# Decoder layer: top-k self-attention, cross-attention and a gated feed-forward

A Trainium2 kernel in raw Bass, and a series of changes to it. Each change is traced through the code, then its result is given.

The kernel runs five hand-written engine programs (sync, gpsimd, scalar, tensor, vector) that are ordered only by semaphores with explicit counts. It goes over the 16 batches twice: the `s_window` functions do top-k self-attention and leave the result in `x1_all` and `x1T_all`, and the `x_window` functions then do cross-attention and the feed-forward part. In the second pass queries and keys are split into high and low parts, and `stack_k` and `stack_q` copy them by DMA into the stacked operands `ks` and `qst`, so that one matmul adds the three partial products of a head. Row 96 of `qst` carries the negated maximum and row 96 of `ks` holds ones. Many buffers that cross engines exist twice, chosen by batch parity, and transfers and instructions add to semaphores whose running totals the consumers wait for.

## The inputs

The reference program's inputs, by name, type and shape:

~~~text
x: float32 [16, 100, 256]
ctx_1024: float32 [16, 361, 256]
L0_attn_Wq: float32 [256, 256]
L0_attn_bq: float32 [256]
L0_attn_Wk: float32 [256, 256]
L0_attn_bk: float32 [256]
L0_attn_Wv: float32 [256, 256]
L0_attn_bv: float32 [256]
L0_attn_Wo: float32 [256, 256]
L0_attn_bo: float32 [256]
L0_attn_Wd: float32 [64, 64]
L0_attn_bd: float32 [64]
L0_attn_Wg: float32 [64, 256]
L0_attn_bg: float32 [64]
L0_attn_Wgp: float32 [256, 64]
L0_attn_bgp: float32 [256]
L0_xattn_Wq: float32 [256, 256]
L0_xattn_bq: float32 [256]
L0_xattn_Wkv: float32 [256, 512]
L0_xattn_bkv: float32 [512]
L0_xattn_Wout: float32 [256, 256]
L0_xattn_bout: float32 [256]
L0_ffn_W_r: float32 [256, 256]
L0_ffn_W_k: float32 [256, 256]
L0_ffn_W_v: float32 [256, 256]
L0_ffn_mu_r: float32 [256]
L0_ffn_mu_k: float32 [256]
~~~

## The kernel

This version passes the check below. Parts that the changes do not touch are left out, as marked.

~~~python
import concourse.bass as bass
from concourse import mybir
from contextlib import ExitStack
F32 = mybir.dt.float32
F32R = mybir.dt.float32r
ACT = mybir.ActivationFunctionType
ALU = mybir.AluOpType
AX = mybir.AxisListType
B, S, D, SC = 16, 100, 256, 361
P = 128
C = D // P
SCP = SC + 1
H1, DH1 = 8, 32
HC1 = P // DH1
TOPK = max(int(S * 0.1), 1)
GATE = H1 * H1
H2, DH2 = 16, 16
NG = H2 // 2
KC = [(0, 128), (128, 128), (256, SC - 256)]
VW = 32
STACK = 3 * C
EPS = 1e-5
SCALE1 = float(DH1) ** -0.5
SCALE2 = float(DH2) ** -0.5
QSW = NG * 2 * S + 56
UNITS = 6
NPT = 3
SLOTS = 6
W_NAMES = ["q1", "k1", "v1", "o1", "q2", "k2", "v2", "o2", "r", "k", "v"]
VEC = {n: i for i, n in enumerate(
    ["bq1_0", "bq1_1", "bk1_0", "bk1_1", "bq2_0", "bq2_1", "bk2_0", "bk2_1",
     "mur_0", "mur_1", "muk_0", "muk_1", "bgp_0", "bgp_1", "bd", "bg"])}
NVEC = len(VEC)
ROWS = ["bv1", "bo1", "bv2", "bo2"]
def decoder_layer(nc, x, xT, ctxT, wpack, vecs, rows, wd, wg, wgp, consts, out):
    es = ExitStack()
    with es:
        def sb(name, shape, dt=F32):
            return es.enter_context(nc.sbuf_tensor(name, shape, dt))
        def sem(name):
            return es.enter_context(nc.semaphore(name))
        def two(make, name, *a):
            return [make(f"{name}{i}", *a) for i in range(2)]
        bank = [es.enter_context(nc.psum_tensor(f"bank{i}", [P, 512], F32)) for i in range(8)]
        w = sb("w", [P, len(W_NAMES), C, D])
        W = {n: w[:, i] for i, n in enumerate(W_NAMES)}
# ... lines 47 to 49 left out
        wgp_sb = sb("wgp_sb", [GATE, D])
        cst = sb("cst", [P, P + HC1 + 2])
        ident = cst[:, 0:P]
        quad_mask = cst[:, P:P + HC1]
        pair_mask = cst[:, P + HC1:P + HC1 + 2]
        row_sb = sb("row_sb", [1, 4 * D])
        ones_row = sb("ones_row", [1, P])
        rowb = sb("rowb", [P, 4, D])
        ROW = {n: rowb[:, i] for i, n in enumerate(ROWS)}
        mhalf = sb("mhalf", [P, 1])
        wkh, wkl, wvh, wvl = (sb(n, [P, C, D], F32R) for n in ("wkh", "wkl", "wvh", "wvl"))
        def v(name):
            return vec[:, VEC[name]:VEC[name] + 1]
# ... lines 63 to 189 left out
        N_W = 7
        def carry(eng):
            eng.sem_inc(carried, 1)
        block = es.enter_context(nc.Block())
        @block.sync
        def _(sp):
# ... lines 196 to 203 left out
            def load_x(b, par, reused):
                if reused:
                    sp.wait_ge(xbo_ok, b - 1)
                    carry(sp)
                sp.dma_start(xin[par][:], x[bass.ds(b, 1)].rearrange("a s d -> (a s) d")).then_inc(x_in[par], 16)
            load_x(0, 0, False)
            load_x(1, 1, False)
            sp.dma_start(ctxf[0][:], ctxT[0]).then_inc(ctx_in[0], 16)
            sp.dma_start(ctxf[1][:], ctxT[1]).then_inc(ctx_in[1], 16)
            with sp.Fori(0, (B - 2) // 2) as i:
                for par in range(2):
                    load_x(2 * i + 2 + par, par, True)
            def stack_k(b, par, free):
                if free:
                    sp.wait_ge(pv_ok, 2 * UNITS * (b - 1))
                    carry(sp)
                for c in range(C):
                    sp.wait_ge(kl_ok, C * b + c + 1)
                    carry(sp)
                    for copy, src in enumerate((kh, kh, kl)):
                        sp.dma_start(ks[par][32 * copy:32 * copy + 32, 4 * c:4 * c + 4, :].bitcast(F32),
                                     src[:, c, :].bitcast(F32)).then_inc(ks_in[par], 16)
            def stack_q(b, par, free):
                if free:
                    sp.wait_ge(pv_ok, 2 * UNITS * (b - 1))
                    carry(sp)
                sp.wait_ge(ql_ok, b + 1)
                carry(sp)
                qv = qst[par][:, 0:NG * 2 * S].bitcast(F32).rearrange("p (c j q) -> p c j q", c=C, j=4)
                for c in range(C):
                    for copy, src in enumerate((qh, ql, qh)):
                        sp.dma_start(qv[32 * copy:32 * copy + 32, c],
                                     src[:, c].bitcast(F32).rearrange("p t q -> p (t q)")).then_inc(qs_in[par], 16)
            def max_row(b, par, half):
                sp.wait_ge(mrow_ok, 2 * b + half + 1)
                carry(sp)
                sp.dma_start(qst[par][96:97, half * 8 * S:(half + 1) * 8 * S].bitcast(F32)
                             .rearrange("p (h q) -> p h q", h=8), mrow[half][:].bitcast(F32)).then_inc(m_in[half], 16)
            def store(b, par):
                sp.wait_ge(ln3, 4 * (b + 1))
                carry(sp)
                sp.dma_start(out[bass.ds(b, 1)].rearrange("a s d -> (a s) d"), x3[par][:]).then_inc(out_done[par], 16)
            def load_ctx(b, par):
                sp.wait_ge(ctxl_ok, b - 1)
                carry(sp)
                sp.dma_start(ctxf[par][:], ctxT[bass.ds(b, 1)].rearrange("a p c s -> (a p) c s")
                             ).then_inc(ctx_in[par], 16)
            def window(b, par, prev2=True, nxt=True, nxt3=True):
                reused = not (isinstance(b, int) and b == 0)
                max_row(b, par, 0)
                if nxt:
                    stack_k(b + 1, 1 - par, reused)
                if prev2:
                    store(b - 2, par)
                if nxt:
                    stack_q(b + 1, 1 - par, reused)
                max_row(b, par, 1)
                if nxt3:
                    load_ctx(b + 3, 1 - par)
            sp.wait_ge(zeroed, 2)
            stack_k(0, 0, False)
            stack_q(0, 0, False)
            load_ctx(2, 0)
            window(0, 0, prev2=False)
            window(1, 1, prev2=False)
            with sp.Fori(0, (B - 6) // 2) as i:
                for k in range(2):
                    window(2 * i + 2 + k, k)
            window(B - 4, 0)
            window(B - 3, 1, nxt3=False)
            window(B - 2, 0, nxt3=False)
            window(B - 1, 1, nxt=False, nxt3=False)
            store(B - 2, 0)
            store(B - 1, 1)
            sp.wait_ge(out_done[0], 16 * B // 2)
            sp.wait_ge(out_done[1], 16 * B // 2)
        @block.gpsimd
        def _(pool):
            pool.memset(ones_row[:], 1.0).then_inc(ones_ok, 1)
            pool.memset(mhalf[:], -0.5)
            def fetch_x(b, par, first):
                if first:
                    pool.wait_ge(xT_in, 16)
                else:
                    pool.wait_ge(v_ps, b - 1)
                pool.tensor_copy(xTb[par][:], xT_all[:, :, bass.ds(b * S, S)]).then_inc(xTb_ok, 1)
            def prepare_x(b, par, first):
                pool.wait_ge(x_in[par], 16 * (b // 2) + 16 if isinstance(b, int) else 8 * (b - par) + 16)
                if not first:
                    pool.wait_ge(ln1, 4 * (b - 2) + 1)
                pool.wait_ge(rows_ok, 2)
                pool.tensor_tensor(xbo[par][:], xin[par][:], ROW["bo1"][0:S], ALU.add).then_inc(xbo_ok, 1)
                if not first:
                    pool.wait_ge(mix_ok, b - 1)
                pool.wait_ge(gate_ok, C)
                pool.tensor_copy(gb[par][:], gate_all[:, :, bass.ds(b, 1)].rearrange("p c a -> p (c a)")
                                 ).then_inc(gb_ok, 1)
            def spread_keys(b, first):
                pool.wait_ge(qk_sb, 2 * C * (b + 1))
                if not first:
                    pool.wait_ge(s_ps, b)
                for c in range(C):
                    last = pool.tensor_tensor(kbd[:, c], kt[:, c:c + 1, :].broadcast_to([P, HC1, S]),
                                              quad_mask.rearrange("p (j a) -> p j a", a=1).broadcast_to([P, HC1, S]),
                                              ALU.mult)
                last.then_inc(kbd_ok, 1)
            def inv_std(n, ln, at, ve_s, rstd_s):
                pool.wait_ge(ln, at)
                carry(pool)
                pool.tensor_scalar(ve[:], mv[:, 1:2], EPS, None, ALU.add).then_inc(ve_s, 1)
                pool.wait_ge(ve_s, n + 1)
                pool.tensor_tensor(rstd[:], ve[:], mhalf[0:S], ALU.pow).then_inc(rstd_s, 1)
            def normalise(b, par):
                pool.wait_ge(rden1_ok, b + 1)
                pool.tensor_tensor(p1[par][:], p1[par][:],
                                   rden1[par][:].rearrange("p (h a) -> p h a", a=1).broadcast_to([S, H1, S]),
                                   ALU.mult).then_inc(pn_ok, 1)
            def s_window(b, par, prev=True, nxt=True):
                if nxt:
                    spread_keys(b + 1, False)
                if prev:
                    inv_std(b - 1, ln1, 4 * (b - 1) + 3, ve1, rstd1)
                normalise(b, par)
                if nxt:
                    prepare_x(b + 1, 1 - par, isinstance(b, int) and b == 0)
            fetch_x(0, 0, True)
            fetch_x(1, 1, True)
            prepare_x(0, 0, True)
            spread_keys(0, True)
            def s_full(b, par):
                s_window(b, par)
                fetch_x(b + 2, par, False)
            s_window(0, 0, prev=False)
            fetch_x(2, 0, False)
            with pool.Fori(0, (B - 4) // 2) as i:
                for k in range(2):
                    s_full(2 * i + 1 + k, (1 + k) % 2)
            s_full(B - 3, 1)
            s_window(B - 2, 0)
            s_window(B - 1, 1, nxt=False)
            inv_std(B - 1, ln1, 4 * (B - 1) + 3, ve1, rstd1)
            def ctx_low(b, par, first):
                pool.wait_ge(ctxh_ok, b + 1)
                pool.tensor_tensor(ctxl[:], ctxf[par][:], ctxh[:].bitcast(F32), ALU.subtract).then_inc(ctxl_ok, 1)
            def q_split(b, first):
                pool.wait_ge(qf_ok, b + 1)
                if not first:
                    pool.wait_ge(ql_ok, b)
                    pool.wait_ge(qh_ok, b)
                for c in range(C):
                    last = pool.tensor_tensor(qm[:, c], qf[:, c:c + 1, :].broadcast_to([P, 2, S]),
                                              pair_mask.rearrange("p (t a) -> p t a", a=1).broadcast_to([P, 2, S]),
                                              ALU.mult)
                last.then_inc(qm_ok, 1)
                pool.wait_ge(qm_ok, b + 1)
                pool.wait_ge(qh_ok, b + 1)
                pool.tensor_tensor(ql[:], qm[:], qh[:].bitcast(F32), ALU.subtract).then_inc(ql_ok, 1)
            def residual2(b, first):
                if not first:
                    pool.wait_ge(ln2, 4 * (b - 1) + 1)
                pool.tensor_tensor(xres[:], x1_all[:, bass.ds(b * D, D)], ROW["bo2"][0:S], ALU.add
                                   ).then_inc(xres_ok, 1)
            def x_window(b, par, prev=True, prev2=True, nxt=True, nxt2=True):
                if prev2:
                    n = b - 2
                    pool.wait_ge(x2T_ok, n + 1)
                    pool.wait_ge(xrk_ok, n) if not (isinstance(b, int) and b == 2) else None
                    pool.tensor_tensor(dx[:], x2T[:, :, 1:1 + S], x2T[:, :, 0:S], ALU.subtract).then_inc(dx_ok, 1)
                    pool.wait_ge(kr_ok, n + 1)
                    pool.tensor_tensor(ka[:], kr[:], kr[:], ALU.mult).then_inc(ka_ok, 1)
                    inv_std(n, ln3, 4 * n + 3, ve3, rstd3)
                if nxt:
                    q_split(b + 1, False)
# ... lines 377 to 381 left out
            def x_tail(n):
                pool.wait_ge(x2T_ok, n + 1)
                pool.wait_ge(xrk_ok, n)
                pool.tensor_tensor(dx[:], x2T[:, :, 1:1 + S], x2T[:, :, 0:S], ALU.subtract).then_inc(dx_ok, 1)
                pool.wait_ge(kr_ok, n + 1)
                pool.tensor_tensor(ka[:], kr[:], kr[:], ALU.mult).then_inc(ka_ok, 1)
                inv_std(n, ln3, 4 * n + 3, ve3, rstd3)
            pool.wait_ge(ln1, 4 * B)
            ctx_low(0, 0, True)
            q_split(0, True)
# ... lines 392 to 406 left out
        def _(act):
# ... lines 408 to 430 left out
            def evac_scores(b, par, first):
                for c in range(C):
                    act.wait_ge(s_ps, b + 1)
                    if not first:
                        act.wait_ge(p1_ok, b - 1)
                    act.activation(s_sb[par][:, HC1 * c:HC1 * c + HC1].rearrange("p h k -> p (h k)"),
                                   b_s[c][0:S, 0:HC1 * S], ACT.Copy).then_inc(s_ok, 1)
            def exps1(b, par, heads, first):
                act.wait_ge(negm_ok, b + 1)
                if not first:
                    act.wait_ge(p1_ok, b)
                for h in heads:
                    act.activation(e1[:, h], s_sb[par][:, h], ACT.Exp, bias=negm1[:, h:h + 1], scale=SCALE1
                                   ).then_inc(e1_ok, 1)
            def evac_pT(b, k, first):
                act.wait_ge(pT_ps, 2 * b + k + 1)
                if not first:
                    act.wait_ge(aT_ps, b)
                act.activation(pT1[:, HC1 * k:HC1 * k + HC1].rearrange("p h k -> p (h k)"),
                               b_pT[0:S, 0:HC1 * S], ACT.Copy).then_inc(pT_sb, 1)
            def evac_aT(b, first):
                act.wait_ge(aT_ps, b + 1)
                if not first:
                    act.wait_ge(mix_ok, b)
                act.activation(aT[:].rearrange("p c q -> p (c q)"), b_aT[:, 0:C * S], ACT.Copy).then_inc(aT_sb, 1)
            def evac_x1T(b):
                act.wait_ge(x1T_ps, b + 1)
                act.activation(x1T_all[:, :, bass.ds(b * S, S)], b_aT[:, 0:C * S].rearrange("p (c q) -> p c q", c=C),
                               ACT.Copy).then_inc(x1T_sb, 1)
            def s_window(b, par, prev=True, prev_first=False, nxt=True, first=False):
                if prev:
                    evac_pT(b - 1, 0, prev_first)
                    evac_pT(b - 1, 1, prev_first)
                exps1(b, par, range(H1), first)
                if nxt:
                    evac_qk(b + 1, False)
                if prev:
                    evac_aT(b - 1, prev_first)
                if nxt:
                    evac_scores(b + 1, 1 - par, isinstance(b, int) and b == 0)
                if prev:
                    evac_x1T(b - 1)
            evac_qk(0, True)
            evac_scores(0, 0, True)
            s_window(0, 0, prev=False, first=True)
            s_window(1, 1, prev_first=True)
            with act.Fori(0, (B - 4) // 2) as i:
                for k in range(2):
                    s_window(2 * i + 2 + k, k)
            s_window(B - 2, 0)
            s_window(B - 1, 1, nxt=False)
            evac_pT(B - 1, 0, False)
            evac_pT(B - 1, 1, False)
            evac_aT(B - 1, False)
            evac_x1T(B - 1)
            def k_high(b, par_prev, c, first):
                act.wait_ge(k_ps, C * b + c + 1)
                if not first and c == 0:
                    act.wait_ge(ks_in[par_prev], 16 * STACK * stacked(b - 1))
                act.activation(kh[:, c], b_m[c][:, 0:SCP], ACT.Identity, bias=v(f"bk2_{c}")).then_inc(kh_ok, 1)
            def stacked(b):
                return b // 2 + 1 if isinstance(b, int) else b // 2 + 1
            def q_full(b, first):
                act.wait_ge(q_ps, b + 1)
                if not first:
                    act.wait_ge(qm_ok, b)
                for c in range(C):
                    last = act.activation(qf[:, c], b_m[1][:, c * S:(c + 1) * S], ACT.Identity, bias=v(f"bq2_{c}"))
                last.then_inc(qf_ok, 1)
            def exp2(b, u, no_slot_wait=False):
                n = 2 * UNITS * b + u
                rows_n = KC[u % 3][1]
                act.wait_ge(t_ps, n + 1)
                if not no_slot_wait:
                    act.wait_ge(pv_ok, n - SLOTS + 1)
                act.activation(pe2[0:rows_n, u % SLOTS],
                               b_t[u % NPT][0:rows_n].rearrange("p (g q) -> p g q", g=2)[:, :, 0:2 * S],
                               ACT.Exp, scale=SCALE2).then_inc(exp_ok, 1)
            def neg_max(b, half, first):
                act.wait_ge(mT_ps, 2 * b + half + 1)
                if not first:
                    act.wait_ge(m_in[half], 16 * b)
                act.activation(mrow[half][:], b_m[0][0:8, 0:S], ACT.Copy, scale=-1.0).then_inc(mrow_ok, 1)
            def out_T(b, first):
                act.wait_ge(pv_ok, 2 * UNITS * (b + 1))
                if not first:
                    act.wait_ge(ot_ps, b)
                act.activation(oT[:].rearrange("p h q -> p (h q)"), b_o[:, 0:4 * S], ACT.Copy).then_inc(oT_ok, 1)
            def att_T(b, first):
                act.wait_ge(at_ps, b + 1)
                if not first:
                    act.wait_ge(y2_ps, b)
                act.activation(attT[:].rearrange("p c q -> p (c q)"), b_m[0][:, 0:C * S], ACT.Copy).then_inc(attT_ok, 1)
            def ffn_T(n, first):
                act.wait_ge(x2T_ps, n + 1)
                if first:
                    act.wait_ge(zeroed, 1)
                else:
                    act.wait_ge(xrk_ok, n)
                act.activation(x2T[:, :, 1:1 + S], b_m[0][:, 0:C * S].rearrange("p (c q) -> p c q", c=C),
                               ACT.Copy).then_inc(x2T_ok, 1)
            def ffn_rk(n, first):
                act.wait_ge(r_ps, n + 1)
                if not first:
                    act.wait_ge(sg_ok, n)
                act.activation(th[:], b_m[1][0:S, 0:D], ACT.Tanh, scale=0.5).then_inc(th_ok, 1)
                act.wait_ge(kf_ps, n + 1)
                if not first:
                    act.wait_ge(ka_ok, n)
                act.activation(kr[:].rearrange("p c q -> p (c q)"), b_m[0][:, 0:C * S], ACT.Relu).then_inc(kr_ok, 1)
            def x_window(b, par, prev=True, prev2=True, nxt=True):
                small = isinstance(b, int)
                if nxt:
# ... lines 544 to 589 left out
        def _(pe):
# ... lines 591 to 622 left out
            def scores(b, par, first):
                pe.wait_ge(qk_sb, 2 * C * (b + 1))
                pe.wait_ge(kbd_ok, b + 1)
                if not first:
                    pe.wait_ge(s_ok, 2 * b)
                for c in range(C):
                    last = pe.matmul(b_s[c][0:S, 0:HC1 * S], qs[:, c], kbd[:, c].rearrange("p h k -> p (h k)"),
                                     start=True, stop=True)
                last.then_inc(s_ps, 1)
            def turn_probs(b, par, k, first):
                pe.wait_ge(pn_ok, b + 1)
                if not first:
                    pe.wait_ge(pT_sb, 2 * b + k)
                for h in range(HC1 * k, HC1 * k + HC1):
                    last = pe.transpose(b_pT[0:S, (h % HC1) * S:(h % HC1 + 1) * S], p1[par][:, h], ident[0:S, 0:S])
                last.then_inc(pT_ps, 1)
# ... lines 639 to 648 left out
            def distil(b, first):
                pe.wait_ge(aT_sb, b + 1)
                if not first:
                    pe.wait_ge(dmix_ok, b)
                pe.matmul(b_d[:, 0:C * S], wd_sb[:], aT[:].rearrange("p c q -> p (c q)"), start=True, stop=True
                          ).then_inc(d_ps, 1)
            def out1(b, first):
                pe.wait_ge(mix_ok, b + 1)
                if not first:
                    pe.wait_ge(ln1, 4 * (b - 1) + 1)
                for c in range(C):
                    last = pe.matmul(b_y[0:S, 0:D], mixT[:, c], W["o1"][:, c], start=(c == 0), stop=(c == C - 1))
                last.then_inc(y1_ps, 1)
            def turn_x1(b):
                pe.wait_ge(ln1, 4 * (b + 1))
                for c in range(C):
                    last = pe.transpose(b_aT[:, c * S:(c + 1) * S], x1b[:, c * P:(c + 1) * P], ident[0:S, 0:S])
                last.then_inc(x1T_ps, 1)
            def s_window(b, par, prev=True, prev_first=False, nxt=True):
                q = 1 - par
                if prev:
                    turn_probs(b - 1, q, 0, prev_first)
                if nxt:
                    project(b + 1, q, False)
                if prev:
                    turn_probs(b - 1, q, 1, False)
                    mix_values(b - 1, q, prev_first)
                if nxt:
                    scores(b + 1, q, False)
                if prev:
                    distil(b - 1, prev_first)
                    out1(b - 1, prev_first)
                    turn_x1(b - 1)
# ... lines 682 to 696 left out
            def split_product(o, pairs):
                todo = [(a, m) for wh, wl, xh, xl in pairs for a, m in ((wh, xh), (wh, xl), (wl, xh))]
                for n, (a, m) in enumerate(todo):
                    last = pe.matmul(o, a, m, start=(n == 0), stop=(n == len(todo) - 1))
                return last
            def proj_k(b, c, wait):
                if c == 0:
                    pe.wait_ge(ctxl_ok, b + 1)
                for s_, n_ in wait:
                    pe.wait_ge(s_, n_)
                co = slice(c * P, (c + 1) * P)
                split_product(b_m[c][:, 0:SCP], [(wkh[:, i, co], wkl[:, i, co], ctxh[:, i], ctxl[:, i])
                                                 for i in range(C)]).then_inc(k_ps, 1)
            def proj_v(b, part, wait):
                for s_, n_ in wait:
                    pe.wait_ge(s_, n_)
                for kc in ((0, 1), (2,))[part]:
                    k0, n = KC[kc]
                    o = b_m[part][0:n, (kc % 2) * D:(kc % 2 + 1) * D]
                    last = split_product(o, [(ctxh[:, i, k0:k0 + n], ctxl[:, i, k0:k0 + n], wvh[:, i], wvl[:, i])
                                             for i in range(C)])
                last.then_inc(v2_ps, 1)
            def head_max(b, par, h, first=False):
                n = H2 * b + h
                if h == 0:
                    pe.wait_ge(ks_in[par], 16 * STACK * (b // 2 + 1))
                    pe.wait_ge(qs_in[par], 16 * STACK * (b // 2 + 1))
                if not (first and h < 2):
                    pe.wait_ge(max_ok, n - 1)
                pe.matmul(b_max[h % 2][0:S, 0:SCP], qst[par][0:96, h * S:(h + 1) * S], ks[par][0:96, h // 2, :],
                          start=True, stop=True).then_inc(max_ps, 1)
            def turn_max(b, par, half, wait):
                pe.wait_ge(max_ok, H2 * b + 8 * half + 8)
                for s_, n_ in wait:
                    pe.wait_ge(s_, n_)
                pe.transpose(b_m[0][0:8, 0:S], m2[par][:, 8 * half:8 * half + 8], ident[0:S, 0:S]).then_inc(mT_ps, 1)
            def t_unit(b, par, u, first=False):
                n = 2 * UNITS * b + u
                gp, (k0, kn) = u // 3, KC[u % 3]
                if u % UNITS == 0:
                    pe.wait_ge(m_in[u // UNITS], 16 * (b + 1))
                if not (first and u < NPT):
                    pe.wait_ge(exp_ok, n - NPT + 1)
                for i in range(2):
                    g = 2 * gp + i
                    last = pe.matmul(b_t[u % NPT][0:kn, i * D:(i + 1) * D], ks[par][:, g, k0:k0 + kn],
                                     qst[par][:, g * 2 * S:g * 2 * S + D], start=True, stop=True)
                last.then_inc(t_ps, 1)
            def pv_unit(b, par, u, first=False):
# ... lines 746 to 758 left out
            def proj_q(b, wait):
                for s_, n_ in wait:
                    pe.wait_ge(s_, n_)
                for c in range(C):
                    for i in range(C):
                        last = pe.matmul(b_m[1][:, c * S:(c + 1) * S], W["q2"][:, i, c * P:(c + 1) * P],
                                         x1T_all[:, i, bass.ds(b * S, S)], start=(i == 0), stop=(i == C - 1))
                last.then_inc(q_ps, 1)
            def turn_out(b, wait):
                pe.wait_ge(oT_ok, b + 1)
                for s_, n_ in wait:
                    pe.wait_ge(s_, n_)
                for k in range(4):
                    last = pe.transpose(b_m[0][0:S, k * P:(k + 1) * P], oT[:, k], ident)
                last.then_inc(ot_ps, 1)
            def turn_att(b):
                pe.wait_ge(att_ok, b + 1)
                av = att[:].rearrange("p h d -> p (h d)")
                for c in range(C):
                    last = pe.transpose(b_m[0][:, c * S:(c + 1) * S], av[:, c * P:(c + 1) * P], ident[0:S, 0:S])
                last.then_inc(at_ps, 1)
            def out2(b, wait):
                pe.wait_ge(attT_ok, b + 1)
                for s_, n_ in wait:
                    pe.wait_ge(s_, n_)
                for c in range(C):
                    last = pe.matmul(b_m[1][0:S, 0:D], attT[:, c], W["o2"][:, c], start=(c == 0), stop=(c == C - 1))
                last.then_inc(y2_ps, 1)
            def turn_x2(n, wait):
                pe.wait_ge(ln2, 4 * (n + 1))
                for s_, n_ in wait:
                    pe.wait_ge(s_, n_)
                for c in range(C):
                    last = pe.transpose(b_m[0][:, c * S:(c + 1) * S], x2[:, c * P:(c + 1) * P], ident[0:S, 0:S])
                last.then_inc(x2T_ps, 1)
# ... lines 794 to 805 left out
            def ffn_out(n):
                pe.wait_ge(ka_ok, n + 1)
                pe.wait_ge(th_ok, n + 1)
                for i in range(C):
                    last = pe.matmul(b_m[1][0:S, 0:D], ka[:, i], W["v"][:, i], start=(i == 0), stop=(i == C - 1))
                last.then_inc(f_ps, 1)
            def x_window(b, par, prev=True, prev2=True, nxt=True):
                first = isinstance(b, int) and b == 0
                pfirst = isinstance(b, int) and b == 1
# ... lines 815 to 885 left out
            pe.wait_ge(wsplit, 4)
            pe.wait_ge(zeroed, 2)
            pe.wait_ge(ln1, 4 * B)
            proj_k(0, 0, [])
            proj_k(0, 1, [])
# ... lines 891 to 918 left out
        def _(dve):
            for t in range(2):
                dve.memset(vx[t][:], 1.0)
                dve.memset(qst[t][:].bitcast(F32), 0.0)
                dve.memset(ks[t][96:128].bitcast(F32), 0.0)
            dve.memset(x2T[:], 0.0).then_inc(zeroed, 1)
            dve.wait_ge(zeroed, 1)
            for t in range(2):
                last = dve.memset(ks[t][96:97].bitcast(F32), 1.0)
            last.then_inc(zeroed, 1)
            dve.wait_ge(xT_in, 16)
            for c in range(C):
                last = dve.tensor_reduce(xsum[:, c], xT_all[:, c].rearrange("p (b s) -> p b s", s=S), AX.X, ALU.add)
            last.then_inc(xsum_ok, 1)
            dve.wait_ge(gate_t, 1)
            dve.tensor_scalar(g1s[:], g1[:], 0.5, 0.5, ALU.mult, ALU.add).then_inc(gate_u, 1)
            dve.wait_ge(rows_ok, 2)
            dve.wait_ge(zeroed, 2)
            def values(b, par):
                dve.wait_ge(v_ps, b + 1)
                if not (isinstance(b, int) and b < 2):
                    dve.wait_ge(aT_ps, b - 1)
                dve.tensor_tensor(v1[par][:], b_v[0:S, 0:D], ROW["bv1"][0:S], ALU.add).then_inc(v_sb, 1)
# ... lines 942 to 954 left out
            def stats(n, ln, y):
                dve.wait_ge(ln, 4 * n + 1)
                dve.bn_stats(st[:], y[:]).then_inc(ln, 1)
                dve.wait_ge(ln, 4 * n + 2)
                carry(dve)
                dve.bn_aggr(mv[:], st[:]).then_inc(ln, 1)
            def norm(n, ln, rstd_s, y, dst):
                dve.wait_ge(ln, 4 * n + 3)
                dve.wait_ge(rstd_s, n + 1)
                return dve.tensor_scalar(dst, y[:], mv[:, 0:1], rstd[:], ALU.subtract, ALU.mult)
            def residual1(b, par):
                dve.wait_ge(y1_ps, b + 1)
                dve.wait_ge(xbo_ok, b + 1)
                dve.tensor_tensor(y1[:], b_y[0:S, 0:D], xbo[par][:], ALU.add).then_inc(ln1, 1)
                stats(b, ln1, y1)
            def norm1(b):
                if not (isinstance(b, int) and b == 0):
                    dve.wait_ge(x1T_ps, b)
                norm(b, ln1, rstd1, y1, x1b[:])
                norm(b, ln1, rstd1, y1, x1_all[:, bass.ds(b * D, D)]).then_inc(ln1, 1)
            def s_window(b, par, prev=True, nxt=True):
                first = isinstance(b, int) and b == 0
                q = 1 - par
                dve.wait_ge(s_ok, 2 * b + 2)
                carry(dve)
                for h in range(H1):
                    last = dve.max(top1[:, h], s_sb[par][:, h])
                last.then_inc(top1_ok, 1)
                dve.wait_ge(top1_ok, b + 1)
                if not first:
                    dve.wait_ge(e1_ok, H1 * b)
                dve.tensor_scalar(negm1[:], top1[:, :, 0], -SCALE1, None, ALU.mult).then_inc(negm_ok, 1)
                for h in range(H1):
                    last = dve.match_replace(rest[:, h], top1[:, h], s_sb[par][:, h], -3.0e38)
                last.then_inc(rest_ok, 1)
                dve.wait_ge(rest_ok, b + 1)
                carry(dve)
                for h in range(H1):
                    last = dve.max(top2[:, h], rest[:, h])
                last.then_inc(top2_ok, 1)
                if prev:
                    distilled(b - 1, q)
                if nxt:
                    values(b + 1, q)
                dve.wait_ge(top2_ok, b + 1)
                dve.wait_ge(e1_ok, H1 * (b + 1))
                if not (isinstance(b, int) and b < 2):
                    dve.wait_ge(pT_ps, 2 * (b - 1))
                for h in range(H1):
                    last = dve.scalar_tensor_tensor(p1[par][:, h], s_sb[par][:, h],
                                                    top2[:, h, TOPK - 9:TOPK - 8], e1[:, h],
                                                    ALU.is_ge, ALU.mult, accum_out=den1[:, h:h + 1])
                    if prev and h == 3:
                        residual1(b - 1, q)
                last.then_inc(p1_ok, 1)
                dve.wait_ge(p1_ok, b + 1)
                dve.reciprocal(rden1[par][:], den1[:]).then_inc(rden1_ok, 1)
                if prev:
                    norm1(b - 1)
# ... lines 1014 to 1020 left out
            dve.wait_ge(w_in, 16 * N_W)
            for hi, src in ((wkh, W["k2"]), (wvh, W["v2"])):
                dve.tensor_copy(hi[:], src).then_inc(wsplit, 1)
            dve.wait_ge(wsplit, 2)
            for hi, lo, src in ((wkh, wkl, W["k2"]), (wvh, wvl, W["v2"])):
                dve.tensor_tensor(lo[:], src, hi[:].bitcast(F32), ALU.subtract).then_inc(wsplit, 1)
            s_window(B - 1, 1, nxt=False)
            distilled(B - 1, 1)
            residual1(B - 1, 1)
            norm1(B - 1)
            def ctx_high(b, par, reuse):
                dve.wait_ge(ctx_in[par], 16 * (b // 2 + 1))
                if reuse:
                    dve.wait_ge(v2_ps, 2 * b)
                dve.tensor_copy(ctxh[:], ctxf[par][:]).then_inc(ctxh_ok, 1)
            def k_low(b, c):
                dve.wait_ge(kh_ok, C * b + c + 1)
                dve.scalar_tensor_tensor(kl[:, c], b_m[c][:, 0:SCP], v(f"bk2_{c}"), kh[:, c].bitcast(F32),
                                         ALU.add, ALU.subtract).then_inc(kl_ok, 1)
            def values2(b, par, part, reuse):
                dve.wait_ge(v2_ps, 2 * b + part + 1)
                if reuse:
                    dve.wait_ge(pv_ok, 2 * UNITS * (b - 1))
                for kc in ((0, 1), (2,))[part]:
                    n = KC[kc][1]
                    dve.tensor_tensor(vx[par][0:n, kc, :, 0:DH2],
                                      b_m[part][0:n, (kc % 2) * D:(kc % 2 + 1) * D].rearrange("p (h d) -> p h d", d=DH2),
                                      ROW["bv2"][0:n].rearrange("p (h d) -> p h d", d=DH2), ALU.add
                                      ).then_inc(v2_sb, 1)
            def q_high(b, par_prev, first):
                dve.wait_ge(qm_ok, b + 1)
                if not first:
                    dve.wait_ge(qs_in[par_prev], 16 * STACK * ((b - 1) // 2 + 1))
                dve.tensor_copy(qh[:], qm[:]).then_inc(qh_ok, 1)
            def head_max(b, par, h, first):
                n = H2 * b + h
                dve.wait_ge(max_ps, n + 1)
                if h == 0 and not first:
                    dve.wait_ge(mT_ps, 2 * (b - 1))
                dve.tensor_reduce(m2[par][:, h:h + 1], b_max[h % 2][0:S, 0:SC], AX.X, ALU.max).then_inc(max_ok, 1)
            def attention(b):
                dve.wait_ge(ot_ps, b + 1)
                ov = b_m[0][0:S, :].rearrange("p (h e) -> p h e", e=VW)
                dve.reciprocal(rden2[:], ov[:, :, DH2]).then_inc(rden2_ok, 1)
                dve.wait_ge(rden2_ok, b + 1)
                if not (isinstance(b, int) and b == 0):
                    dve.wait_ge(at_ps, b)
                dve.tensor_tensor(att[:], ov[:, :, 0:DH2],
                                  rden2[:].rearrange("p (h a) -> p h a", a=1).broadcast_to([S, H2, DH2]),
                                  ALU.mult).then_inc(att_ok, 1)
            def residual2(b):
                dve.wait_ge(y2_ps, b + 1)
                dve.wait_ge(xres_ok, b + 1)
                dve.tensor_tensor(y2[:], b_m[1][0:S, 0:D], xres[:], ALU.add).then_inc(ln2, 1)
                stats(b, ln2, y2)
            def norm2(b):
                if not (isinstance(b, int) and b == 0):
                    dve.wait_ge(x2T_ps, b)
                norm(b, ln2, rstd2, y2, x2[:]).then_inc(ln2, 1)
            def shift_mix(n):
                dve.wait_ge(dx_ok, n + 1)
                if not (isinstance(n, int) and n == 0):
                    dve.wait_ge(kf_ps, n)
                for c in range(C):
# ... lines 1085 to 1088 left out
            def sigmoid_r(n):
                dve.wait_ge(th_ok, n + 1)
                dve.tensor_scalar(sg[:], th[:], 0.5, 0.5, ALU.mult, ALU.add).then_inc(sg_ok, 1)
            def residual3(n):
                dve.wait_ge(f_ps, n + 1)
                dve.wait_ge(sg_ok, n + 1)
                dve.tensor_tensor(rv[:], b_m[1][0:S, 0:D], sg[:], ALU.mult).then_inc(rv_ok, 1)
                dve.wait_ge(rv_ok, n + 1)
                dve.tensor_tensor(y3[:], rv[:], x2[:], ALU.add).then_inc(ln3, 1)
                stats(n, ln3, y3)
            def norm3(n, par):
                if not (isinstance(n, int) and n < 2):
                    dve.wait_ge(out_done[par], 16 * (n // 2))
                norm(n, ln3, rstd3, y3, x3[par][:]).then_inc(ln3, 1)
            def x_window(b, par, prev=True, prev2=True, nxt=True, nxt2=True):
                small = isinstance(b, int)
                fm = small and b < 2
# ... lines 1106 to 1151 left out
            values2(0, 0, 1, False)
            q_high(0, None, True)
            ctx_high(1, 1, True)
            x_window(0, 0, prev=False, prev2=False)
            x_window(1, 1, prev2=False)
            x_window(2, 0)
            x_window(3, 1)
            with dve.Fori(0, (B - 6) // 2) as i:
                for k in range(2):
                    x_window(2 * i + 4 + k, k)
            x_window(B - 2, 0, nxt2=False)
            x_window(B - 1, 1, nxt=False, nxt2=False)
            shift_mix(B - 2)
            sigmoid_r(B - 2)
            residual3(B - 2)
            attention(B - 1)
            norm3(B - 2, 0)
            residual2(B - 1)
            norm2(B - 1)
            shift_mix(B - 1)
            sigmoid_r(B - 1)
            residual3(B - 1)
            norm3(B - 1, 1)
def kernel(**inputs):
    import numpy as np
    import concourse.bacc as bacc
    from concourse.bass_utils import run_bass_kernel_spmd
    a = {k: np.asarray(v_) for k, v_ in inputs.items()}
    def chunks(m):
        return m.reshape(C, P, -1).transpose(1, 0, 2)
    order = np.arange(D).reshape(C, 4, 32).transpose(0, 2, 1).reshape(D)
    wkv = a["L0_xattn_Wkv"].reshape(D, D, 2)
    mats = [a["L0_attn_Wq"].T, a["L0_attn_Wk"].T, a["L0_attn_Wv"].T, a["L0_attn_Wo"].T,
            a["L0_xattn_Wq"][:, order], wkv[:, order, 0], wkv[:, :, 1], a["L0_xattn_Wout"],
            a["L0_ffn_W_r"].T, a["L0_ffn_W_k"].T, a["L0_ffn_W_v"].T]
    wpack = np.stack([chunks(m) for m in mats], axis=1)
    bkv = a["L0_xattn_bkv"].reshape(D, 2)
    cols = [a["L0_attn_bq"], a["L0_attn_bk"], a["L0_xattn_bq"][order], bkv[order, 0],
            a["L0_ffn_mu_r"], a["L0_ffn_mu_k"], a["L0_attn_bgp"]]
    vecs = np.zeros((P, NVEC), np.float32)
    for i, m in enumerate(cols):
        vecs[:, 2 * i:2 * i + 2] = m.reshape(C, P).T
    vecs[:, VEC["bd"]] = np.concatenate([a["L0_attn_bd"]] * (P // GATE))
    vecs[0:GATE, VEC["bg"]] = a["L0_attn_bg"]
    rows = np.concatenate([a["L0_attn_bv"], a["L0_attn_bo"], bkv[:, 1], a["L0_xattn_bout"]]).reshape(1, 4 * D)
    wd = np.zeros((P, P), np.float32)
    for i in range(P // GATE):
        wd[i * GATE:(i + 1) * GATE, i * GATE:(i + 1) * GATE] = a["L0_attn_Wd"].T
    part = np.arange(P)
    consts = np.concatenate([np.eye(P), part[:, None] // DH1 == np.arange(HC1),
                             part[:, None] // (P // 2) == np.arange(2)], axis=1).astype(np.float32)
    xT = a["x"].reshape(B * S, C, P).transpose(2, 1, 0)
    ctxT = np.zeros((B, P, C, SCP), np.float32)
    ctxT[:, :, :, 0:SC] = a["ctx_1024"].reshape(B, SC, C, P).transpose(0, 3, 2, 1)
    arrays = {"x": a["x"], "xT": xT, "ctxT": ctxT, "wpack": wpack, "vecs": vecs, "rows": rows, "wd": wd,
              "wg": chunks(a["L0_attn_Wg"].T), "wgp": a["L0_attn_Wgp"].T, "consts": consts}
    nc = bacc.Bacc("TRN2", target_bir_lowering=False, num_devices=1)
    arrays = {f"in_{k}": np.ascontiguousarray(m) for k, m in arrays.items()}
    args = [nc.dram_tensor(k, m.shape, mybir.dt.from_np(m.dtype), kind="ExternalInput").ap()
            for k, m in arrays.items()]
    out = nc.dram_tensor("out_0", (B, S, D), F32, kind="ExternalOutput").ap()
    decoder_layer(nc, *args, out)
    r = run_bass_kernel_spmd(nc, [arrays], core_ids=[0])
    return r.results[0]["out_0"]
~~~

## The check

Each version is built for the chip and then run in the instruction-level simulator with its race detector on. The run must end, and the outputs must be finite and agree with the reference within bounds. A version can fail by a data race (a PSUM bank conflict among them), a semaphore race, a deadlock, NaN or inf, wrong values, a read of memory that it has not written, or a refusal by the build. The simulator fills memory that was never written with NaN and refuses most reads of bytes that still belong to an earlier tile.

## Change 1, to the kernel above

~~~diff
--- before.py
+++ after.py
@@ -230,10 +230,11 @@
                 sp.wait_ge(ql_ok, b + 1)
                 carry(sp)
                 qv = qst[par][:, 0:NG * 2 * S].bitcast(F32).rearrange("p (c j q) -> p c j q", c=C, j=4)
-                for c in range(C):
+                for j in range(4):
                     for copy, src in enumerate((qh, ql, qh)):
-                        sp.dma_start(qv[32 * copy:32 * copy + 32, c],
-                                     src[:, c].bitcast(F32).rearrange("p t q -> p (t q)")).then_inc(qs_in[par], 16)
+                        sp.dma_start(qv[32 * copy:32 * copy + 32, :, j, :],
+                                     src[32 * j:32 * j + 32].bitcast(F32).rearrange("p c t q -> p c (t q)")
+                                     ).then_inc(qs_in[par], 16)
             def max_row(b, par, half):
                 sp.wait_ge(mrow_ok, 2 * b + half + 1)
                 carry(sp)
~~~

The change makes `stack_q` copy `qh` and `ql` into `qst` in contiguous 32-partition slices, one per `j` and covering both `c`, so each call issues twelve transfers instead of six. Two things are to be checked: whether the `16 * STACK` thresholds on `qs_in` equal what one `stack_q` call adds, and whether partitions `32 * j` to `32 * j + 31` hold head pair `j` under `order`.

The loops `for j in range(4)` and three copies make twelve transfers, so one `stack_q` call adds 12 * 16 = 192 to `qs_in[par]`. `STACK = 3 * C` is still 6. For batch 0, `head_max` waits for `16 * STACK * (b // 2 + 1)`, which is 96, half of that sum. The Trainium skill, page "DMA: Bandwidth & Descriptors", states that completion is not FIFO per issuing engine and that only the full count means the data has landed. Increments from different transfers can make up the 96, so PE can read columns of `qst[0]` that the transfers have not yet written. That wait is a semaphore race. Batch 2 waits for 192, which batch 0 alone supplies.

`order` puts channel `32 * j + i` of a chunk at partition `4 * i + j`. Partitions `32 * j` to `32 * j + 31` therefore hold eight channels of each of the four head pairs, while `ks` keeps one pair per group. The products would be wrong as well. The race is met first, because it stands at the wait before the first matmul that reads `qst`.

Verdict: it fails with a semaphore race.

Result: the version failed with a semaphore race.

~~~text
SemaphoreRace: PE (I-2217) waits for semaphore $164 qs_in0 >= 96, which can be met by SP (I-106) (incremented it to 16), SP (I-107) (incremented it to 32), SP (I-108) (incremented it to 48), SP (I-109) (incremented it to 64), SP (I-110) (incremented it to 80), SP (I-111) (incremented it to 96) and also by SP (I-110) (incremented it to 80), SP (I-111) (incremented it to 96), SP (I-112) (incremented it to 112), SP (I-113) (incremented it to 128), SP (I-114) (incremented it to 144), SP (I-115) (incremented it to 160): on hardware the wait may pass after either.
~~~

## Change 2, to the kernel above

~~~diff
--- before.py
+++ after.py
@@ -18,7 +18,6 @@
 NG = H2 // 2
 KC = [(0, 128), (128, 128), (256, SC - 256)]
 VW = 32
-STACK = 3 * C
 EPS = 1e-5
 SCALE1 = float(DH1) ** -0.5
 SCALE2 = float(DH2) ** -0.5
@@ -220,9 +219,10 @@
                 for c in range(C):
                     sp.wait_ge(kl_ok, C * b + c + 1)
                     carry(sp)
-                    for copy, src in enumerate((kh, kh, kl)):
-                        sp.dma_start(ks[par][32 * copy:32 * copy + 32, 4 * c:4 * c + 4, :].bitcast(F32),
-                                     src[:, c, :].bitcast(F32)).then_inc(ks_in[par], 16)
+                    for j in range(4):
+                        for copy, src in enumerate((kh, kh, kl)):
+                            sp.dma_start(ks[par][32 * copy:32 * copy + 32, 4 * c + j, :].bitcast(F32),
+                                         src[32 * j:32 * j + 32, c, :].bitcast(F32)).then_inc(ks_in[par], 16)
             def stack_q(b, par, free):
                 if free:
                     sp.wait_ge(pv_ok, 2 * UNITS * (b - 1))
@@ -230,10 +230,11 @@
                 sp.wait_ge(ql_ok, b + 1)
                 carry(sp)
                 qv = qst[par][:, 0:NG * 2 * S].bitcast(F32).rearrange("p (c j q) -> p c j q", c=C, j=4)
-                for c in range(C):
+                for j in range(4):
                     for copy, src in enumerate((qh, ql, qh)):
-                        sp.dma_start(qv[32 * copy:32 * copy + 32, c],
-                                     src[:, c].bitcast(F32).rearrange("p t q -> p (t q)")).then_inc(qs_in[par], 16)
+                        sp.dma_start(qv[32 * copy:32 * copy + 32, :, j, :],
+                                     src[32 * j:32 * j + 32].bitcast(F32).rearrange("p c t q -> p c (t q)")
+                                     ).then_inc(qs_in[par], 16)
             def max_row(b, par, half):
                 sp.wait_ge(mrow_ok, 2 * b + half + 1)
                 carry(sp)
@@ -486,7 +487,7 @@
             def k_high(b, par_prev, c, first):
                 act.wait_ge(k_ps, C * b + c + 1)
                 if not first and c == 0:
-                    act.wait_ge(ks_in[par_prev], 16 * STACK * stacked(b - 1))
+                    act.wait_ge(ks_in[par_prev], 16 * 12 * C * stacked(b - 1))
                 act.activation(kh[:, c], b_m[c][:, 0:SCP], ACT.Identity, bias=v(f"bk2_{c}")).then_inc(kh_ok, 1)
             def stacked(b):
                 return b // 2 + 1 if isinstance(b, int) else b // 2 + 1
@@ -719,8 +720,8 @@
             def head_max(b, par, h, first=False):
                 n = H2 * b + h
                 if h == 0:
-                    pe.wait_ge(ks_in[par], 16 * STACK * (b // 2 + 1))
-                    pe.wait_ge(qs_in[par], 16 * STACK * (b // 2 + 1))
+                    pe.wait_ge(ks_in[par], 16 * 12 * C * (b // 2 + 1))
+                    pe.wait_ge(qs_in[par], 16 * 12 * (b // 2 + 1))
                 if not (first and h < 2):
                     pe.wait_ge(max_ok, n - 1)
                 pe.matmul(b_max[h % 2][0:S, 0:SCP], qst[par][0:96, h * S:(h + 1) * S], ks[par][0:96, h // 2, :],
@@ -1050,7 +1051,7 @@
             def q_high(b, par_prev, first):
                 dve.wait_ge(qm_ok, b + 1)
                 if not first:
-                    dve.wait_ge(qs_in[par_prev], 16 * STACK * ((b - 1) // 2 + 1))
+                    dve.wait_ge(qs_in[par_prev], 16 * 12 * ((b - 1) // 2 + 1))
                 dve.tensor_copy(qh[:], qm[:]).then_inc(qh_ok, 1)
             def head_max(b, par, h, first):
                 n = H2 * b + h
@@ -1179,14 +1180,13 @@
     a = {k: np.asarray(v_) for k, v_ in inputs.items()}
     def chunks(m):
         return m.reshape(C, P, -1).transpose(1, 0, 2)
-    order = np.arange(D).reshape(C, 4, 32).transpose(0, 2, 1).reshape(D)
     wkv = a["L0_xattn_Wkv"].reshape(D, D, 2)
     mats = [a["L0_attn_Wq"].T, a["L0_attn_Wk"].T, a["L0_attn_Wv"].T, a["L0_attn_Wo"].T,
-            a["L0_xattn_Wq"][:, order], wkv[:, order, 0], wkv[:, :, 1], a["L0_xattn_Wout"],
+            a["L0_xattn_Wq"], wkv[:, :, 0], wkv[:, :, 1], a["L0_xattn_Wout"],
             a["L0_ffn_W_r"].T, a["L0_ffn_W_k"].T, a["L0_ffn_W_v"].T]
     wpack = np.stack([chunks(m) for m in mats], axis=1)
     bkv = a["L0_xattn_bkv"].reshape(D, 2)
-    cols = [a["L0_attn_bq"], a["L0_attn_bk"], a["L0_xattn_bq"][order], bkv[order, 0],
+    cols = [a["L0_attn_bq"], a["L0_attn_bk"], a["L0_xattn_bq"], bkv[:, 0],
             a["L0_ffn_mu_r"], a["L0_ffn_mu_k"], a["L0_attn_bgp"]]
     vecs = np.zeros((P, NVEC), np.float32)
     for i, m in enumerate(cols):
@@ -1199,7 +1199,7 @@
         wd[i * GATE:(i + 1) * GATE, i * GATE:(i + 1) * GATE] = a["L0_attn_Wd"].T
     part = np.arange(P)
     consts = np.concatenate([np.eye(P), part[:, None] // DH1 == np.arange(HC1),
-                             part[:, None] // (P // 2) == np.arange(2)], axis=1).astype(np.float32)
+                             part[:, None] // DH2 % 2 == np.arange(2)], axis=1).astype(np.float32)
     xT = a["x"].reshape(B * S, C, P).transpose(2, 1, 0)
     ctxT = np.zeros((B, P, C, SCP), np.float32)
     ctxT[:, :, :, 0:SC] = a["ctx_1024"].reshape(B, SC, C, P).transpose(0, 3, 2, 1)
~~~

The change stacks `ks` and `qst` from contiguous 32-partition slices, drops the `order` permutation from weights and biases, redefines `pair_mask` and rewrites the `ks_in` and `qs_in` thresholds. Two things are to be checked: whether every wait on `ks_in` and `qs_in` matches the transfers `stack_k` and `stack_q` issue per batch, and whether `pair_mask` and the unpermuted channels put each head in its own `qst` columns.

`stack_k` issues 4 * 3 transfers for each of two `c`, 24 in all, which adds 384 to `ks_in[par]`. `stack_q` issues 12 and adds 192 to `qs_in[par]`. Each parity sees every second batch, so batch `b` is number `b // 2 + 1` on its semaphore. `head_max` and `k_high` wait for multiples of `16 * 12 * C` = 384, and `head_max` and `q_high` for multiples of `16 * 12` = 192. Every wait equals the full sum, so one missing transfer keeps it closed. The `pv_ok` wait holds back the next stacking of the same parity.

Without `order`, partition `p` of chunk `c` is channel `128 * c + p`. Slice `j` is then pair `g = 4 * c + j`: 16 rows of head `2 * g`, then 16 of head `2 * g + 1`. `part // DH2 % 2` is 0 on the first 16 and 1 on the next, so `t` selects one head. Its columns start at `(2 * g + t) * S`, which `head_max` reads as `h * S`; `t_unit` starts at `g * 2 * S`. `ks` group `4 * c + j` comes from the same slice, row for row.

Verdict: it passes the check.

Result: the version passed the check.

## Change 3, on top of change 2

~~~diff
--- before.py
+++ after.py
@@ -282,13 +282,21 @@
         def _(pool):
             pool.memset(ones_row[:], 1.0).then_inc(ones_ok, 1)
             pool.memset(mhalf[:], -0.5)
+            for t in range(2):
+                pool.memset(vx[t][:], 1.0)
+                pool.memset(qst[t][:].bitcast(F32), 0.0)
+                pool.memset(ks[t][96:128].bitcast(F32), 0.0)
+            pool.memset(x2T[:], 0.0).then_inc(zeroed, 1)
+            pool.wait_ge(zeroed, 1)
+            for t in range(2):
+                last = pool.memset(ks[t][96:97].bitcast(F32), 1.0)
+            last.then_inc(zeroed, 1)
             def fetch_x(b, par, first):
                 if first:
                     pool.wait_ge(xT_in, 16)
                 else:
                     pool.wait_ge(v_ps, b - 1)
                 pool.tensor_copy(xTb[par][:], xT_all[:, :, bass.ds(b * S, S)]).then_inc(xTb_ok, 1)
-            def prepare_x(b, par, first):
                 pool.wait_ge(x_in[par], 16 * (b // 2) + 16 if isinstance(b, int) else 8 * (b - par) + 16)
                 if not first:
                     pool.wait_ge(ln1, 4 * (b - 2) + 1)
@@ -310,7 +318,6 @@
                 last.then_inc(kbd_ok, 1)
             def inv_std(n, ln, at, ve_s, rstd_s):
                 pool.wait_ge(ln, at)
-                carry(pool)
                 pool.tensor_scalar(ve[:], mv[:, 1:2], EPS, None, ALU.add).then_inc(ve_s, 1)
                 pool.wait_ge(ve_s, n + 1)
                 pool.tensor_tensor(rstd[:], ve[:], mhalf[0:S], ALU.pow).then_inc(rstd_s, 1)
@@ -326,10 +333,9 @@
                     inv_std(b - 1, ln1, 4 * (b - 1) + 3, ve1, rstd1)
                 normalise(b, par)
                 if nxt:
-                    prepare_x(b + 1, 1 - par, isinstance(b, int) and b == 0)
+                    pass
             fetch_x(0, 0, True)
             fetch_x(1, 1, True)
-            prepare_x(0, 0, True)
             spread_keys(0, True)
             def s_full(b, par):
                 s_window(b, par)
~~~

The change adds initial memsets to the gpsimd program, folds the body of `prepare_x` into `fetch_x`, and drops `carry(pool)` from `inv_std`. Two things are to be checked: whether the `ln1` and `mix_ok` waits inside `fetch_x` can be met without the `spread_keys` queued behind them, and whether all writes of `vx`, `qst`, `ks` and `x2T` are ordered and complete when `zeroed` reaches 2.

`fetch_x(2, 0, False)` follows `s_window(0, 0, prev=False)` and now waits for `ln1 >= 1`. DVE gives that in `residual1(0)`, which waits for `y1_ps >= 1` from PE's `out1(0)`. In PE's `s_window`, `out1(b - 1, prev_first)` stands behind `scores(b + 1, q, False)`, here `scores(2)`, which waits for `kbd_ok >= 3`. `spread_keys(0)` and `spread_keys(1)` give 2, and `spread_keys(2)` is queued behind this `fetch_x`. The circle closes, so the wait cannot be met and the `mix_ok` wait is never reached.

That fault lies at batch 2; another comes at the start. The DVE program keeps its own `dve.memset(vx[t][:], 1.0)` as first instruction, and gpsimd now writes `vx[0]` with no wait before it. Nothing orders the two writes: a data race on `vx[0]`, and likewise on the other buffers. Both store 1.0 there, so these bytes alone would be unharmed on a chip. But `zeroed` now gets four increments, and the two `x2T` memsets bring it to 2 with neither `ks[t][96:97]` memset required to be done.

Verdict: it fails with a data race.

Result: the version failed with a data race.

~~~text
RaceCondition: Single-core race (core 0)
WRITE(vx0) without proper synchronization with prior op WRITE(vx0) which is DVE instruction #1, but this WRITE is only synchronized with DVE instructions through #0.
Prior Instruction I-4212 : DVE Memset out=[dt.float32@vx0_set:[[1536, 128], [1, 1536]]] mode=Const constant=1065353216 
Current Instruction I-613 :  PL Memset out=[dt.float32@vx0_set:[[1536, 128], [1, 1536]]] mode=Const constant=1065353216 
~~~

## Change 4, to the kernel above

~~~diff
--- before.py
+++ after.py
@@ -220,9 +220,10 @@
                 for c in range(C):
                     sp.wait_ge(kl_ok, C * b + c + 1)
                     carry(sp)
-                    for copy, src in enumerate((kh, kh, kl)):
-                        sp.dma_start(ks[par][32 * copy:32 * copy + 32, 4 * c:4 * c + 4, :].bitcast(F32),
-                                     src[:, c, :].bitcast(F32)).then_inc(ks_in[par], 16)
+                    for j in range(4):
+                        for copy, src in enumerate((kh, kh, kl)):
+                            sp.dma_start(ks[par][32 * copy:32 * copy + 32, 4 * c + j, :].bitcast(F32),
+                                         src[32 * j:32 * j + 32, c, :].bitcast(F32)).then_inc(ks_in[par], 16)
             def stack_q(b, par, free):
                 if free:
                     sp.wait_ge(pv_ok, 2 * UNITS * (b - 1))
~~~

The change makes `stack_k` fill `ks` one group at a time from contiguous 32-partition slices of `kh` and `kl`, with twelve transfers per `c` instead of three. Two things are to be checked: whether the `16 * STACK` thresholds on `ks_in` in `head_max` and `k_high` cover all transfers of a batch, and whether the channels stacked in `ks` match those `stack_q` places in `qst` under `order`.

With four `j` and three copies, `stack_k` issues twelve transfers per `c`, 24 per batch, and adds 384 to `ks_in[par]`. `STACK` is still 6, so `head_max` for batch 0 waits for 96, six transfers out of 24. The twelve of `c = 0` alone add 192, so the wait can pass before any transfer of `c = 1` is issued. Among the twelve, which ones supply the 96 is not fixed: the Trainium skill, page "DMA: Bandwidth & Descriptors", says that an intermediate value does not tell which bytes have landed. PE's wait on `ks_in[0]` is a semaphore race. `k_high` uses the same 96 before it overwrites `kh`.

`stack_q` still spreads 128 partitions over 32 rows of four groups, so partition `4 * i + j` lands in row `i` of group `j`, and under `order` that is channel `32 * j + i`. Partition `32 * j + r` of `kh` holds channel `32 * (r % 4) + 8 * j + r // 4`. The rows of `ks` and `qst` no longer match, a second fault. It would appear only in stored values, while the race stands before the first `head_max` matmul.

Verdict: it fails with a semaphore race.

Result: the version failed with a semaphore race.

~~~text
SemaphoreRace: PE (I-2312) waits for semaphore $157 ks_in0 >= 96, which can be met by SP (I-96) (incremented it to 16), SP (I-97) (incremented it to 32), SP (I-98) (incremented it to 48), SP (I-99) (incremented it to 64), SP (I-100) (incremented it to 80), SP (I-101) (incremented it to 96) and also by SP (I-100) (incremented it to 80), SP (I-101) (incremented it to 96), SP (I-102) (incremented it to 112), SP (I-103) (incremented it to 128), SP (I-104) (incremented it to 144), SP (I-105) (incremented it to 160): on hardware the wait may pass after either.
~~~

## Change 5, on top of change 2

~~~diff
--- before.py
+++ after.py
@@ -1199,7 +1199,7 @@
         wd[i * GATE:(i + 1) * GATE, i * GATE:(i + 1) * GATE] = a["L0_attn_Wd"].T
     part = np.arange(P)
     consts = np.concatenate([np.eye(P), part[:, None] // DH1 == np.arange(HC1),
-                             part[:, None] // DH2 % 2 == np.arange(2)], axis=1).astype(np.float32)
+                             part[:, None] // (P // 2) == np.arange(2)], axis=1).astype(np.float32)
     xT = a["x"].reshape(B * S, C, P).transpose(2, 1, 0)
     ctxT = np.zeros((B, P, C, SCP), np.float32)
     ctxT[:, :, :, 0:SC] = a["ctx_1024"].reshape(B, SC, C, P).transpose(0, 3, 2, 1)
~~~

The change defines the `pair_mask` columns of `consts` by which half of the 128 partitions a row lies in, in place of alternating 16-partition blocks. Two things are to be checked: whether `pair_mask` separates the two `DH2`-channel heads inside each 32-partition slice that `stack_q` copies, and whether each head's columns of `qst` in `head_max` and `t_unit` contain that head's channels alone.

`part // (P // 2)` is 0 on partitions 0 to 63 and 1 on 64 to 127. `stack_q` copies slices `32 * j` to `32 * j + 31`, so slices 0 and 1 lie wholly in the lower half and slices 2 and 3 in the upper. In the version it starts from the channels are not permuted, so slice `j` of chunk `c` holds 16 rows of head `2 * g` and 16 of head `2 * g + 1`, with `g = 4 * c + j`. All 32 rows of a slice get the same mask value, and the two heads are not separated.

`q_split` multiplies `qf` by this mask, and `qh` and `ql` follow from `qm`. For `j` of 0 or 1, the `qst` columns of head `2 * g` hold 32 channels, so `head_max` and `t_unit` form the sum of both heads' products. The columns of head `2 * g + 1` are zero: every score is 0, and its attention is a plain mean over the 361 keys. For `j` of 2 or 3 the roles are exchanged. No semaphore or transfer changes and everything stays finite, so the run ends with all 16 heads wrong.

Verdict: it gives wrong values.

Result: the version gave wrong values.

~~~text
output 0 (16, 100, 256): relative error 2.108e-01 (under 2e-2 is asked for); farthest at (8, 89, 3): 0.8876981139183044 for -0.5708954334259033
~~~
